# Single-instruction softplus for the Mamba time step on the Scalar engine, with the Vector step removed and the Scalar and GpSimd schedules reordered

A Trainium2 kernel in raw Bass, reviewed for correctness before it was run.

## The reference

~~~python
import numpy as np
import jax
import jax.numpy as jnp
def _softmax(x, axis=-1):
    return jax.nn.softmax(x, axis=axis)
def _gelu(x):
    return jax.nn.gelu(x, approximate=True)
def _silu(x):
    return jax.nn.silu(x)
def _sigmoid(x):
    return jax.nn.sigmoid(x)
def _layernorm(x, axis=-1, eps=1e-05):
    m = jnp.mean(x, axis=axis, keepdims=True)
    v = jnp.var(x, axis=axis, keepdims=True)
    return (x - m) / jnp.sqrt(v + eps)
def _scatter_add(tgt, idx, src, axis=0):
    return tgt.at[idx].add(src)
def _segment_sum(src, seg, n):
    return jax.ops.segment_sum(src, seg, n)
kernel_name = 'mk_conv_seq_d2_conv_nchw192_r2_2932e1'
def setup_inputs(seed: int=0):
    np.random.seed(seed)
    _w = jnp.asarray
    def _rec_inputs():
        import jax
        import jax.numpy as jnp
        _gk = jax.random.key(seed)
        x = -0.0002221 + 1 * jax.random.normal(jax.random.fold_in(_gk, 1), (8, 96, 64, 64), jnp.float32)
        return x
    x = _rec_inputs()
    def _L0_conv_setup():
        import jax, jax.numpy as jnp
        import numpy as np
        B, C, H, W = (8, 96, 64, 64)
        E, HID, TOP_K = (4, 192, 2)
        key = jax.random.key(seed)
        ks = jax.random.split(key, 5)
        sn = lambda k, sh, sc: jax.random.normal(k, sh, jnp.float32) * sc
        return {'x': jax.random.normal(ks[0], (B, C, H, W), jnp.float32), 'router_w': sn(ks[1], (E, C), C ** (-0.5)), 'router_b': jnp.zeros((E,), jnp.float32), 'fc1_w': sn(ks[2], (E, HID, C), C ** (-0.5)), 'fc1_b': jnp.zeros((E, HID), jnp.float32), 'fc2_w': sn(ks[3], (E, C, HID), HID ** (-0.5)), 'fc2_b': jnp.zeros((E, C), jnp.float32), 'scale': jnp.array([0.1], jnp.float32)}
    _L0_conv_all = _L0_conv_setup()
    _L0_conv_in = {k: v for k, v in _L0_conv_all.items() if k in ('router_w', 'router_b', 'fc1_w', 'fc1_b', 'fc2_w', 'fc2_b', 'scale')}
    del _L0_conv_all
    def _L1_conv_setup():
        import jax, jax.numpy as jnp
        import numpy as np
        D_MODEL = 96
        D_STATE = 16
        D_CONV = 4
        EXPAND = 2
        D_INNER = EXPAND * D_MODEL
        DT_RANK = (D_MODEL + 15) // 16
        B_SZ, H_IMG, W_IMG = (4, 32, 32)
        LN_EPS = 1e-05
        def _mamba(x, W_in, conv_w, conv_b, W_xproj, W_dt, b_dt, A_log, D, W_out):
            Bb, L, _ = x.shape
            xz = x @ W_in
            xr, z = jnp.split(xz, 2, axis=-1)
            xc = jnp.transpose(xr, (0, 2, 1))
            xc = jax.lax.conv_general_dilated(xc, conv_w[:, None, :], (1,), [(D_CONV - 1, 0)], dimension_numbers=('NCH', 'OIH', 'NCH'), feature_group_count=D_INNER)
            xr = jax.nn.silu(jnp.transpose(xc + conv_b[None, :, None], (0, 2, 1)))
            dbl = xr @ W_xproj
            dt = jax.nn.softplus(dbl[..., :DT_RANK] @ W_dt + b_dt)
            Bm = dbl[..., DT_RANK:DT_RANK + D_STATE]
            Cm = dbl[..., DT_RANK + D_STATE:]
            A = -jnp.exp(A_log)
            def step(h, inp):
                dt_t, B_t, C_t, x_t = inp
                h = jnp.exp(dt_t[:, :, None] * A) * h + (dt_t * x_t)[:, :, None] * B_t[:, None, :]
                y_t = jnp.einsum('ben,bn->be', h, C_t)
                return (h, y_t)
            h0 = jnp.zeros((Bb, D_INNER, D_STATE), x.dtype)
            xs = (dt.transpose(1, 0, 2), Bm.transpose(1, 0, 2), Cm.transpose(1, 0, 2), xr.transpose(1, 0, 2))
            _, ys = jax.lax.scan(step, h0, xs)
            y = ys.transpose(1, 0, 2) + xr * D
            y = y * jax.nn.silu(z)
            return y @ W_out
        key = jax.random.key(seed)
        ks = jax.random.split(key, 8)
        s = lambda k, shape, sc: jax.random.normal(k, shape, jnp.float32) * sc
        dt_bias = float(np.log(np.expm1(0.01)))
        return {'x': jax.random.normal(ks[0], (B_SZ, D_MODEL, H_IMG, W_IMG), jnp.float32), 'gamma': jnp.ones((D_MODEL,), jnp.float32), 'beta': jnp.zeros((D_MODEL,), jnp.float32), 'W_in': s(ks[1], (D_MODEL, 2 * D_INNER), 0.05), 'conv_w': s(ks[2], (D_INNER, D_CONV), 0.3), 'conv_b': jnp.zeros((D_INNER,), jnp.float32), 'W_xproj': s(ks[3], (D_INNER, DT_RANK + 2 * D_STATE), 0.05), 'W_dt': s(ks[4], (DT_RANK, D_INNER), 0.1), 'b_dt': jnp.full((D_INNER,), dt_bias, jnp.float32), 'A_log': jnp.log(jnp.tile(jnp.arange(1, D_STATE + 1, dtype=jnp.float32), (D_INNER, 1))), 'D': jnp.ones((D_INNER,), jnp.float32), 'W_out': s(ks[5], (D_INNER, D_MODEL), 0.05)}
    _L1_conv_all = _L1_conv_setup()
    _L1_conv_in = {k: v for k, v in _L1_conv_all.items() if k in ('gamma', 'beta', 'W_in', 'conv_w', 'conv_b', 'W_xproj', 'W_dt', 'b_dt', 'A_log', 'D', 'W_out')}
    del _L1_conv_all
    return {'x': x, 'L0_conv_router_w': _L0_conv_in['router_w'], 'L0_conv_router_b': _L0_conv_in['router_b'], 'L0_conv_fc1_w': _L0_conv_in['fc1_w'], 'L0_conv_fc1_b': _L0_conv_in['fc1_b'], 'L0_conv_fc2_w': _L0_conv_in['fc2_w'], 'L0_conv_fc2_b': _L0_conv_in['fc2_b'], 'L0_conv_scale': _L0_conv_in['scale'], 'L1_conv_gamma': _L1_conv_in['gamma'], 'L1_conv_beta': _L1_conv_in['beta'], 'L1_conv_W_in': _L1_conv_in['W_in'], 'L1_conv_conv_w': _L1_conv_in['conv_w'], 'L1_conv_conv_b': _L1_conv_in['conv_b'], 'L1_conv_W_xproj': _L1_conv_in['W_xproj'], 'L1_conv_W_dt': _L1_conv_in['W_dt'], 'L1_conv_b_dt': _L1_conv_in['b_dt'], 'L1_conv_A_log': _L1_conv_in['A_log'], 'L1_conv_D': _L1_conv_in['D'], 'L1_conv_W_out': _L1_conv_in['W_out']}
def reference(x, L0_conv_router_w, L0_conv_router_b, L0_conv_fc1_w, L0_conv_fc1_b, L0_conv_fc2_w, L0_conv_fc2_b, L0_conv_scale, L1_conv_gamma, L1_conv_beta, L1_conv_W_in, L1_conv_conv_w, L1_conv_conv_b, L1_conv_W_xproj, L1_conv_W_dt, L1_conv_b_dt, L1_conv_A_log, L1_conv_D, L1_conv_W_out):
    import jax
    import jax.numpy as jnp
    def _L0_conv_ref(x, router_w, router_b, fc1_w, fc1_b, fc2_w, fc2_b, scale):
        import jax, jax.numpy as jnp
        import numpy as np
        B, C, H, W = (8, 96, 64, 64)
        E, HID, TOP_K = (4, 192, 2)
        b, c, h, w = x.shape
        e = router_w.shape[0]
        tokens = jnp.transpose(x, (0, 2, 3, 1)).reshape(b, h * w, c)
        logits = tokens @ router_w.T + router_b
        topv, topi = jax.lax.top_k(logits, TOP_K)
        wts = jax.nn.softmax(topv, axis=-1)
        gates = jnp.sum(jax.nn.one_hot(topi, e, dtype=tokens.dtype) * wts[..., None], axis=-2)
        out = jnp.zeros_like(tokens)
        for ei in range(e):
            hid = jax.nn.gelu(tokens @ fc1_w[ei].T + fc1_b[ei], approximate=False)
            y_e = hid @ fc2_w[ei].T + fc2_b[ei]
            out = out + gates[..., ei:ei + 1] * y_e
        out = jnp.transpose(out.reshape(b, h, w, c), (0, 3, 1, 2))
        return x + scale[0] * out
    def _L1_conv_ref(x, gamma, beta, W_in, conv_w, conv_b, W_xproj, W_dt, b_dt, A_log, D, W_out):
        import jax, jax.numpy as jnp
        import numpy as np
        D_MODEL = 96
        D_STATE = 16
        D_CONV = 4
        EXPAND = 2
        D_INNER = EXPAND * D_MODEL
        DT_RANK = (D_MODEL + 15) // 16
        B_SZ, H_IMG, W_IMG = (4, 32, 32)
        LN_EPS = 1e-05
        def _mamba(x, W_in, conv_w, conv_b, W_xproj, W_dt, b_dt, A_log, D, W_out):
            Bb, L, _ = x.shape
            xz = x @ W_in
            xr, z = jnp.split(xz, 2, axis=-1)
            xc = jnp.transpose(xr, (0, 2, 1))
            xc = jax.lax.conv_general_dilated(xc, conv_w[:, None, :], (1,), [(D_CONV - 1, 0)], dimension_numbers=('NCH', 'OIH', 'NCH'), feature_group_count=D_INNER)
            xr = jax.nn.silu(jnp.transpose(xc + conv_b[None, :, None], (0, 2, 1)))
            dbl = xr @ W_xproj
            dt = jax.nn.softplus(dbl[..., :DT_RANK] @ W_dt + b_dt)
            Bm = dbl[..., DT_RANK:DT_RANK + D_STATE]
            Cm = dbl[..., DT_RANK + D_STATE:]
            A = -jnp.exp(A_log)
            def step(h, inp):
                dt_t, B_t, C_t, x_t = inp
                h = jnp.exp(dt_t[:, :, None] * A) * h + (dt_t * x_t)[:, :, None] * B_t[:, None, :]
                y_t = jnp.einsum('ben,bn->be', h, C_t)
                return (h, y_t)
            h0 = jnp.zeros((Bb, D_INNER, D_STATE), x.dtype)
            xs = (dt.transpose(1, 0, 2), Bm.transpose(1, 0, 2), Cm.transpose(1, 0, 2), xr.transpose(1, 0, 2))
            _, ys = jax.lax.scan(step, h0, xs)
            y = ys.transpose(1, 0, 2) + xr * D
            y = y * jax.nn.silu(z)
            return y @ W_out
        Bb, C, Hh, Ww = x.shape
        x_flat = x.reshape(Bb, C, Hh * Ww).transpose(0, 2, 1)
        mu = x_flat.mean(-1, keepdims=True)
        var = ((x_flat - mu) ** 2).mean(-1, keepdims=True)
        x_norm = (x_flat - mu) * jax.lax.rsqrt(var + LN_EPS) * gamma + beta
        x_in = jnp.concatenate([x_norm, x_norm[:, ::-1]], axis=0)
        out2 = _mamba(x_in, W_in, conv_w, conv_b, W_xproj, W_dt, b_dt, A_log, D, W_out)
        out_fwd, out_rev = (out2[:Bb], out2[Bb:, ::-1])
        out = (out_fwd + out_rev) * 0.5 + x_flat
        return out.transpose(0, 2, 1).reshape(Bb, C, Hh, Ww)
    def _gn(v, G=32, eps=1e-05):
        B_, C_, H_, W_ = v.shape
        g = v.reshape(B_, G, C_ // G, H_, W_)
        m = jnp.mean(g, axis=(2, 3, 4), keepdims=True)
        s = jnp.var(g, axis=(2, 3, 4), keepdims=True)
        return ((g - m) / jnp.sqrt(s + eps)).reshape(v.shape)
    def _ln_c(v, eps=1e-06):
        m = jnp.mean(v, axis=1, keepdims=True)
        s = jnp.var(v, axis=1, keepdims=True)
        return (v - m) / jnp.sqrt(s + eps)
    def _ln_t(v, eps=1e-05):
        m = jnp.mean(v, axis=-1, keepdims=True)
        s = jnp.var(v, axis=-1, keepdims=True)
        return (v - m) / jnp.sqrt(s + eps)
    def _to_tokens(v):
        B_, C_, H_, W_ = v.shape
        return v.reshape(B_, C_, H_ * W_).transpose(0, 2, 1)
    def _from_tokens(t, like):
        B_, C_, H_, W_ = like.shape
        return t.transpose(0, 2, 1).reshape(B_, C_, H_, W_)
    x = _L0_conv_ref(x, L0_conv_router_w, L0_conv_router_b, L0_conv_fc1_w, L0_conv_fc1_b, L0_conv_fc2_w, L0_conv_fc2_b, L0_conv_scale)
    x = _L1_conv_ref(x, L1_conv_gamma, L1_conv_beta, L1_conv_W_in, L1_conv_conv_w, L1_conv_conv_b, L1_conv_W_xproj, L1_conv_W_dt, L1_conv_b_dt, L1_conv_A_log, L1_conv_D, L1_conv_W_out)
    return x
_drawn_inputs = setup_inputs
def setup_inputs(seed=0):
    import zlib
    import numpy as np
    out = dict(_drawn_inputs(seed))
    spreads = {'L0_conv_router_b': (0.0, 0.8),
     'L0_conv_fc1_b': (0.0, 0.8),
     'L0_conv_fc2_b': (0.0, 0.8),
     'L1_conv_gamma': (1.0, 0.6),
     'L1_conv_beta': (0.0, 0.8),
     'L1_conv_conv_b': (0.0, 0.783),
     'L1_conv_b_dt': (-4.600165843963623, 0.6),
     'L1_conv_D': (1.0, 0.6)}
    factors = {'L1_conv_W_xproj': 8.0, 'L1_conv_W_dt': 8.0, 'L1_conv_A_log': 8.0}
    for name, (base, spread) in spreads.items():
        noise = np.random.default_rng([zlib.crc32(name.encode()), seed]).standard_normal(out[name].shape)
        drawn = base * np.exp(spread * noise) if base else spread * noise
        out[name] = jnp.asarray(drawn.astype(out[name].dtype))
    for name, factor in factors.items():
        out[name] = (out[name] * factor).astype(out[name].dtype)
    return out
~~~

## The kernel before

This version passed the check below.

Parts that the change does not touch are left out, as marked.

~~~python
import concourse.bass as bass
from concourse import mybir
from contextlib import ExitStack
import numpy as np
IMGS, C, PIX = 8, 96, 4096
E, HID = 4, 192
DI, NST, RANK, TAPS = 192, 16, 6, 4
P = 128
CH = 512
NCH = PIX // CH
NT = DI * NST // P
HT = E * HID // P
GRP = 32
DR = DI - P
BLK = IMGS * PIX // P
WIN = CH + 2 * (TAPS - 1)
PADW = PIX + 2 * (TAPS - 1)
BODIES = 2 * NCH
LN_EPS = 1e-5
BATCH = 4
NB = NT // BATCH
QUADS = NST // 4
GROUPS = DI // GRP
LOW = 2
HIGH = NB - LOW
SLOTS = 5
RING = 3
GATED = ((14, 15, 16), (14, 15, 17))
LEAD = 2
BC = 2 * NST
# ... lines 31 to 36 left out
HIGH_SLOTS = ((0, 1, 2, 0), (1, 2, 0, 1))
def slot(par, s):
    return 3 + s if s < LOW else HIGH_SLOTS[par][s - LOW]
def summed_before(par, s):
# ... lines 41 to 43 left out
    for b in range(s - 1, LOW - 1, -1):
        if HIGH_SLOTS[par][b - LOW] == mine:
            return True, b
    return False, max(b for b in range(LOW, NB) if HIGH_SLOTS[1 - par][b - LOW] == mine)
def selectors():
    perm = np.zeros((P, QUADS, P), np.float32)
# ... lines 50 to 65 left out
WB = 3
D_BANKS = [("D1", 1), ("D0", 2)]
# ... lines 68 to 82 left out
PB = 8
# ... lines 84 to 91 left out
ROUTED = ((1,), (2, 3), (4, 5), (6, 7), (), (), (), ())
def prologue_fills():
    out = router_fills(0)
    for j in range(NCH):
# ... lines 96 to 103 left out
        if j == 5:
            out += [("d0", name, bank) for name, bank in D_BANKS]
        if j == 7:
            out += [("d1", name, bank) for name, bank in D_BANKS]
# ... lines 108 to 119 left out
PROLOGUE = Prologue()
PRO = [PROLOGUE.fills[i] - count(D_BANKS, i) for i in range(WB)]
# ... lines 122 to 131 left out
PER_IMAGE = [sum(fills(run, i) for run in kinds()) for i in range(WB)]
# ... lines 133 to 163 left out
def moe_mamba(nc, A):
    f32, bf16 = mybir.dt.float32, mybir.dt.bfloat16
    ALU, ACT, AX = mybir.AluOpType, mybir.ActivationFunctionType, mybir.AxisListType
    ctx = ExitStack()
    with ctx:
        def sb(name, shape, dt=f32):
            return ctx.enter_context(nc.sbuf_tensor(name, shape, dt))
        def sem(name):
            return ctx.enter_context(nc.semaphore(name))
        def dram(name, shape):
            return nc.dram_tensor(name, shape, f32, kind="Internal").ap()
# ... lines 175 to 193 left out
        w_u = sb("w_u", [C + 1, TAPS, DI])
        cb = [sb("cb0", [P, 1]), sb("cb1", [DR, 1])]
        wx = [sb("wx0", [P, RANK + BC]), sb("wx1", [DR, RANK + BC])]
        wxT = sb("wxT", [RANK, DI])
        wdt = sb("wdt", [RANK, DI])
        w_d = [sb("wd0", [P, DI + BC]), sb("wd1", [DR + 1, DI + BC])]
        araw = sb("araw", [P, NT])
        amat = sb("amat", [P, NT])
# ... lines 202 to 212 left out
        EPS = konst[:, 0:1]
# ... lines 214 to 223 left out
        S = sb("S", [P, 3, CH])
# ... lines 225 to 229 left out
        X = sb("X", [P, SLOTS, BATCH, CH])
# ... lines 231 to 238 left out
        ps = [ctx.enter_context(nc.psum_tensor(f"ps{i}", [P, CH], f32)) for i in range(8)]
        p_a, p_b, p_y, p_w = ps[0:RING], ps[3], ps[4], ps[5:8]
        p_all = p_w + ps[0:5]
        x0 = X[0:C, 0:2, :, :]
        xi = (x0, bR[0:C], cR[0:C])
        def router_x(i):
            return xi[0] if i == 0 else xi[2 - i % 2]
        def strips(i):
            return lo[:, 2 * (i % 2):2 * (i % 2) + 2, :]
        def spread_of(t, w):
            return t.rearrange("p a t -> p (a t)")[:, 0:w * E].rearrange("p (b e) -> p b e", e=E)
        s_ld = sem("weights_loaded")
        s_ldm = sem("expert_weights_loaded")
        s_ldr = sem("router_weights_loaded")
        s_wr = sem("router_weights_cleared")
        s_moe = sem("expert_weights_ready")
        s_zero = sem("padding_ready")
        s_cst = sem("setup_vector")
        s_setup_act = sem("setup_scalar")
        s_ready = sem("setup_done")
        s_xl = [sem("router_x_loaded0"), sem("router_x_loaded1"), sem("router_x_loaded2")]
        s_gm = sem("gate_math")
        s_ge = sem("gate_exp")
        s_pad = sem("padding_stored")
        s_pr = [sem(f"work_bank{i}_ready") for i in range(PB)]
        s_pf = [sem(f"work_bank{i}_free") for i in range(PB)]
        s_sp = [sem("softplus_steps_high"), sem("softplus_steps_low")]
        s_dtx = [sem("dtx_high_ready"), sem("dtx_low_ready")]
        s_slo = sem("low_stored")
        s_shi = sem("high_stored")
        s_bc = sem("bc_copied")
        s_sbc = sem("bc_stored")
        s_lo = sem("low_replicated")
        s_hi = sem("high_replicated")
        s_b = sem("b_replicated")
        s_c = sem("c_replicated")
        s_pb = sem("b_in_psum")
        s_exp = sem("dA_ready")
        s_bl = sem("dBx_low_ready")
        s_bh = sem("dBx_high_ready")
        s_scan = sem("h_ready")
        s_seen = sem("batch_scanned")
        s_carry = sem("carry_ready")
        s_hc = sem("hC_ready")
        s_sum = sem("y_summed")
        s_ev = sem("y_evacuated")
        s_open = sem("y_bank_opened")
        s_seed = sem("y_seeded")
        s_xs = sem("x_seeded")
        s_fs = sem("residual_seeded")
        s_ys = [sem("forward_y_high_stored"), sem("forward_y_low_stored")]
        s_yl = [sem("forward_y_high_loaded"), sem("forward_y_low_loaded")]
        s_gelu = sem("gelu_done")
# ... lines 292 to 316 left out
        def _(sp):
# ... lines 318 to 320 left out
            for_experts = [
                (w1[:, :], A["w1T"]), (b1[:, :], A["b1"]), (ident[:, :], A["c_ident"]),
                (scl[:, :], A["scale"].partition_broadcast(P)), (rb[:, :], A["router_b"].partition_broadcast(P)),
                (hid[0:3 * E, 1, :], A["c_gate"][:, 0:CH]), (hid[0:3 * E, 2, 0:HT * P - CH], A["c_gate"][:, CH:HT * P]),
                (b2f[:, :], A["b2"]), (w2[:, :, :], A["w2T"]), (mean[:, :], A["c_mean"]),
            ]
            loads = [
                (w_in[:, :], A["w_in"]), (gam[:, :], A["gamma"]), (bet[:, :], A["beta"]),
                (cb[0][:, :], A["conv_b"][0:P, :]), (cb[1][:, :], A["conv_b"][P:DI, :]),
                (wx[0][:, :], A["w_x"][0:P, :]), (wx[1][:, :], A["w_x"][P:DI, :]), (wxT[:, :], A["w_xT"]),
                (wdt[:, :], A["w_dt"]), (w_d[1][DR:DR + 1, 0:DI], A["b_dt"].rearrange("c o -> o c")),
                (araw[:, :], A["a_log"]), (dvec[0][:, :], A["d"][0:P, :]), (dvec[1][0:DR, :], A["d"][P:DI, :]),
                (wo0[:, :], A["w_out"][0:P, :]), (wo1[:, :], A["w_out_low"]),
                (red[:, :], A["c_red"]), (mask[:, :], A["c_mask"]),
# ... lines 335 to 337 left out
            for credit in (s_x2s, s_xns, s_out, s_sbc, *s_ys):
                sp.sem_inc(credit, 16)
            for credit in (s_slo, s_shi):
                sp.sem_inc(credit, 32)
            sp.sem_inc(s_xp, 16 * (NCH - 1))
# ... lines 343 to 373 left out
            def store_low(b, par):
                wait_alone(s_dtx[1], b + 1)
                sp.dma_start(lo_d[par, 0:DR, :], S[0:DR, 2, :]).then_inc(s_slo, 16)
                sp.dma_start(lo_d[par, DR:P, :], bc[0:DR, :]).then_inc(s_slo, 16)
            def store_bc(b, par):
                wait_alone(s_bc, b + 1)
                sp.dma_start(bc_d[par, :, :], bc[DR:DR + BC, :]).then_inc(s_sbc, 16)
            def store_high(b, par):
                wait_alone(s_dtx[0], b + 1)
                for k in range(2):
                    sp.dma_start(hi_d[par, P * k:P * k + P, :], S[:, k, :]).then_inc(s_shi, 16)
            def load_b(b, par):
                wait_alone(s_sbc, b * 16 + 32)
# ... lines 387 to 395 left out
            def load_low(b, par):
                wait_alone(s_slo, b * 32 + 64)
                for k in range(4):
                    sp.dma_start(lo[GRP * k:GRP * k + GRP, :, :], lo_d[par, :, :].rearrange("(x c) t -> c x t", c=GRP)).then_inc(s_lo, 16)
            def load_high(b, par):
                wait_alone(s_shi, b * 32 + 64)
                for k in range(4):
                    sp.dma_start(hi[GRP * k:GRP * k + GRP, par, :, :], hi_d[par, :, :].rearrange("(x c) t -> c x t", c=GRP)).then_inc(s_hi, 16)
# ... lines 404 to 510 left out
        def _(pe):
# ... lines 512 to 550 left out
            def setup_products(u):
# ... lines 552 to 554 left out
                mm(out[:, 0:DI], wxT[:, 0:P], wdt[:, :], start=True, stop=True)
                ready(u, "SD", mm(out[0:DR, DI:2 * DI], wxT[:, P:DI], wdt[:, :], start=True, stop=True))
                out = begin(u, "SA")
                for q in range(QUADS):
# ... lines 559 to 581 left out
            def project(half, par, rev, u):
                out, a, m = begin(u, f"U{half}"), P * half, (P, DR)[half]
                for t in range(TAPS):
                    at = 2 * (TAPS - 1) - t if rev else t
# ... lines 586 to 591 left out
            def project_dt(par, x, u):
# ... lines 593 to 595 left out
                outs = begin(u, "D1"), begin(u, "D0")
                for out, name, a, m in ((outs[0], "D1", P, DR + BC), (outs[1], "D0", 0, P)):
                    mm(out[0:m, :], w_d[0][:, a:a + m], xr[0][:, par, :], start=True, stop=False)
                    ready(u, name, mm(out[0:m, :], w_d[1][:, a:a + m], xr[1][0:DR + 1, par, :], start=False, stop=True))
            def y_begin(low, n, first, f, par):
                pe.wait_ge(s_seed, n * 2 + (1 if low else 2))
# ... lines 602 to 632 left out
            for j in range(NCH):
# ... lines 634 to 668 left out
                if j == 5:
                    project_dt(0, by["u0"], by["d0"])
                if j == 7:
                    project_dt(1, by["u1"], by["d1"])
# ... lines 673 to 754 left out
        def _(act):
            A_ = nc.scalar.activation
# ... lines 757 to 759 left out
            def begin(u, name):
                bank, at = u.at[name]
                act.wait_ge(s_pr[bank], at + 1)
                return p_all[bank]
            def free(u, name, ins):
                ins.then_inc(s_pf[u.at[name][0]], 1)
            def main_tables():
                nc.scalar.preload_act_table_set("natural_log_exp_and_others")
            def copy_gates(u):
                free(u, "GT", A_(gT[:, :], begin(u, "GT")[0:3 * E, :], ACT.Copy))
            def gelu_tiles(u, tiles):
                for m in tiles:
                    free(u, f"H{m}", A_(hid[:, m, :], begin(u, f"H{m}")[:, :], ACT.Gelu, bias=b1[:, m:m + 1]))
            def gelu(u, tiles):
                gelu_tiles(u, tiles)
                main_tables()
            def copy_strips(i, u):
                for half in range(2):
                    free(u, f"RL{half}", A_(strips(i)[:, half, :], begin(u, f"RL{half}")[:, :], ACT.Copy))
            def gate_exp(k, first, end):
                eg = spread_of(yr1[:, :, :], BLK)[:, first * (PIX // P):end * (PIX // P), :]
                act.wait_ge(s_gm, k)
                A_(eg, eg, ACT.Exp).then_inc(s_ge, 1)
            def setup_copies(u):
                out = begin(u, "SB")
                free(u, "SB", A_(w_g[C:C + 1, :], out[0:1, 0:DI + 2 * P], ACT.Copy))
                out = begin(u, "SD")
                A_(w_d[0][:, 0:DI], out[:, 0:DI], ACT.Copy).then_inc(s_setup_act, 1)
                free(u, "SD", A_(w_d[1][0:DR, 0:DI], out[0:DR, DI:2 * DI], ACT.Copy))
            def copy_x2(u, pc):
                out = begin(u, "Y2")
                act.wait_ge(s_x2s, pc * 16 + 16)
                free(u, "Y2", A_(x2p[:, :], out[0:C, :], ACT.Copy))
            def ln_centred(u, pc):
                out = begin(u, "MU")
                act.wait_ge(s_xn, pc + 1)
                A_(sq[:, :], out[0:C, :], ACT.Square).then_inc(s_sqr, 1)
                free(u, "MU", A_(xc[:, :], out[0:C, :], ACT.Copy))
            def seed_x(v, pc):
                bank, at = v.at["Y2"]
                act.wait_ge(s_pf[bank], at + 1)
                act.wait_ge(s_xp, pc * 16)
                A_(p_w[bank][0:C, :], xp[:, :], ACT.Copy).then_inc(s_xs, 1)
            def seed_out(u, f):
                bank, at = u.at["OUT"]
                act.wait_ge(s_pf[bank], at + 1)
                act.wait_ge(s_xf, f * 16 + 16)
                A_(p_w[bank][0:C, :], xf[:, :], ACT.Copy).then_inc(s_fs, 1)
            def copy_out(u):
                free(u, "OUT", A_(xf[:, :], begin(u, "OUT")[0:C, :], ACT.Copy))
            def ln_rstd(u, pc):
                out = begin(u, "VAR")
                free(u, "VAR", A_(sq[:, :], out[0:C, :], ACT.Ln, bias=EPS[0:C, :]))
                bank, at = u.at["VAR"]
                act.wait_ge(s_pf[bank], at + 2)
                A_(sq[:, :], sq[:, :], ACT.Exp, scale=-0.5).then_inc(s_rs, 1)
            def silu_x(u, par):
                begin(u, "U1")
                for k, m in enumerate((P, DR)):
                    free(u, f"U{k}", A_(xr[k][0:m, par, :], begin(u, f"U{k}")[0:m, :], ACT.Silu, bias=cb[k][:, :]))
            def silu_z(u, zpar):
                for k, sz in ((1, sz1), (0, sz0)):
                    free(u, f"Z{k}", A_(sz[:, zpar, :], begin(u, f"Z{k}")[:, :], ACT.Silu))
            LOG = (S[:, 0, :], S[0:DR, 2, :])
            ROWS_OF = (P, DR)
            def softplus_start(k, u, b):
                act.wait_ge((s_shi, s_slo)[k], b * 32 + 32)
                A_(LOG[k], begin(u, f"D{k}")[0:ROWS_OF[k], :], ACT.Abs).then_inc(s_sp[k], 1)
                act.wait_ge(s_sp[k], b * 3 + 1)
                A_(LOG[k], LOG[k], ACT.Exp, scale=-1.0).then_inc(s_sp[k], 1)
            def softplus_log(k, b):
                act.wait_ge(s_sp[k], b * 3 + 2)
                A_(LOG[k], LOG[k], ACT.Ln, bias=1.0).then_inc(s_sp[k], 1)
            def copy_bc(u, b):
                act.wait_ge(s_sbc, b * 16 + 16)
                A_(bc[DR:DR + BC, :], p_w[u.at["D1"][0]][DR:DR + BC, :], ACT.Copy).then_inc(s_bc, 1)
            def copy_b(n, h, par):
                if h == 0:
                    act.wait_ge(s_b, n * 64 + 64)
                act.wait_ge(s_bh, n * HIGH + (h + 1))
                A_(p_b[:, :], bR[:, par, h, :], ACT.Copy).then_inc(s_pb, 1)
            def exp_dA(n, i, par):
                if i == 0:
                    act.wait_ge(s_lo, n * 64 + 64)
                if i == LOW * BATCH:
                    act.wait_ge(s_hi, n * 64 + 64)
                act.wait_ge(s_scan, n * NT + (i - RING + 1 + 8))
                _, group = tile(i)
                dt = lo[:, group - HIGH, :] if i < LOW * BATCH else hi[:, par, group, :]
                A_(p_a[i % RING][:, :], dt, ACT.Exp, scale=amat[:, column(i):column(i) + 1]).then_inc(s_exp, 1)
            def seed(n, low, par):
                act.wait_ge(s_ev, n * 2 + (2 if low else 3))
                A_(p_y[:, :], xr[low][:, par, :], ACT.Copy, scale=dvec[low][:, :]).then_inc(s_seed, 1)
            def evacuate(n, low, f):
                act.wait_ge(s_ys[low], f * 16 + 16)
                act.wait_ge(s_sum, n * NB + (NB + (LOW if low else NB)))
                A_(yf[:, low, :], p_y[:, :], ACT.Copy).then_inc(s_ev, 1)
            by = PROLOGUE.by
            copy_strips(0, by["r0"])
# ... lines 859 to 861 left out
            for j in range(NCH):
                u = by[f"p{j}"]
                if j > 0:
                    copy_x2(by[f"p{j - 1}"], j - 1)
                    copy_gates(u)
                gelu_tiles(u, range(2))
                if j > 0:
                    ln_centred(by[f"p{j - 1}"], j - 1)
                gelu_tiles(u, range(2, HT))
                if j == 1:
                    setup_copies(by["setup"])
                for i in ROUTED[j]:
                    copy_strips(i, by[f"r{i}"])
                if j == 0:
                    copy_gates(u)
                if j == 4:
                    for c in range(2):
                        silu_x(by[f"u{c}"], c)
                if j > 0:
                    main_tables()
                    ln_rstd(by[f"p{j - 1}"], j - 1)
                if j == 2:
                    act.wait_ge(s_gm, 2)
                    A_(amat[:, :], amat[:, :], ACT.Exp).then_inc(s_setup_act, 1)
                if j == 5:
                    gate_exp(3, 1, IMGS)
                    for k in (1, 0):
                        softplus_start(k, by["d0"], 0)
                        if k == 1:
                            copy_bc(by["d0"], 0)
                        softplus_log(k, 0)
            for i in range(LEAD):
                exp_dA(0, i, 0)
            for m in (HT - 2, HT - 1):
                bank, at = by[f"p{NCH - 1}"].at[f"G{m}"]
                act.wait_ge(s_pf[bank], at + 2)
            act.wait_ge(s_open, 1)
            def body(img, q, rev, odd, head, last, before, p0, u, even, ahead):
                n, pc = body_number(img, q, rev, odd), piece_number(img, q, rev)
                par, nxt = odd, 1 - odd
                nrev = (rev == 1) != (last and odd == 1)
                for i in range(NT):
                    if i + LEAD < NT:
                        exp_dA(n, i + LEAD, par)
                    else:
                        exp_dA(n + 1, i + LEAD - NT, nxt)
                    if i == 0:
                        if not odd:
                            seed_x(u, pc)
                        softplus_start(1, u, n + 1)
                    if i == 1:
                        copy_bc(u, n + 1)
                        softplus_log(1, n + 1)
                    if i == 2:
                        softplus_start(0, u, n + 1)
                    if i == 3:
                        softplus_log(0, n + 1)
                    if i == 5:
                        copy_b(n, 0, par)
                        if before == 0:
                            evacuate(n - 1, 0, img * NCH + (NCH - 1 if rev else q * 2 + odd - 1))
                            seed(n, 1, par)
                    if i == 6 and before != 0:
                        seed(n, 1, par)
                    if i == 6:
                        if before == 1:
                            seed_out(u, finished(img, q, rev, odd)[2])
                        if not odd:
                            copy_x2(u, pc - 1)
                    if i == 7 and not odd:
                        ln_centred(u, pc - 1)
                    if i == 8:
                        if before == 1:
                            copy_out(u)
                        copy_b(n, 1, par)
                    if i == 9 and not odd:
                        copy_gates(u)
                    if i == 10 and not odd:
                        ln_rstd(u, pc - 1)
                    if i == 11:
                        gelu(u, range(3, 6) if odd else range(3))
                    if i == 12:
                        copy_b(n, 2, par)
                    if i == 13 and not rev:
                        evacuate(n, 1, img * NCH + q * 2 + odd)
# ... lines 947 to 949 left out
                    if i == 16:
                        copy_b(n, 3, par)
                    if i == 19:
                        silu_x(u, par)
                        if nrev:
                            silu_z(u, nxt)
                        main_tables()
            bodies(act, body)
            act.wait_ge(s_tail, 1)
            A_(xf[:, :], p_b[0:C, :], ACT.Copy).then_inc(s_tail, 1)
        @block.vector
        def _(dve):
            V = nc.vector
            dve.sem_inc(s_scan, 8)
            step = [0]
            def link(ins):
                step[0] += 1
                ins.then_inc(s_cst, 1)
                dve.wait_ge(s_cst, step[0])
            def setup_experts():
                dve.wait_ge(s_ldm, 16 * N_EXPERT_LOADS)
                link(V.memset(konst[:, 0:1], LN_EPS))
                link(V.tensor_copy(gsel[:, 0:4, :], hid[0:3 * E, 1, :].rearrange("p (r c) -> p r c", r=4)))
# ... lines 973 to 980 left out
                link(V.tensor_tensor(centre[:, :], ident[0:C, 0:C], mean[:, :], ALU.subtract))
                dve.sem_inc(s_moe, 1)
                link(V.memset(hi[0:C + 1, 1, 0, 0:TAPS - 1], 0.0))
                link(V.memset(hi[0:1, 1, 2:4, :], 1.0))
                dve.sem_inc(s_zero, 1)
            def setup_scan():
                dve.wait_ge(s_ld, 16 * N_LOADS)
                link(V.tensor_scalar(w_g[0:C, :], w_in[:, :], gam[:, :], None, ALU.mult))
                link(V.tensor_scalar(wo0[:, :], wo0[:, :], 0.5, None, ALU.mult))
                link(V.tensor_scalar(wo1[:, :], wo1[:, :], 0.5, None, ALU.mult))
                link(V.memset(dvec[1][DR:P, :], 0.0))
                link(V.memset(w_d[1][DR:DR + 1, DI:DI + BC], 0.0))
                link(V.memset(xr[1][DR:P, :, :], 0.0))
                link(V.memset(xr[1][DR:DR + 1, :, :], 1.0))
                for k in range(2):
                    m = (P, DR)[k]
                    for half in range(2):
                        link(V.tensor_copy(w_d[k][0:m, DI + NST * half:DI + NST * half + NST].rearrange("p (k q) -> p k q", k=4),
                                           wx[k][:, RANK + NST * half:RANK + NST * half + NST].rearrange("p (q k) -> p k q", k=4)))
            def setup_products(u):
                spread = X[:, 3, 0, 0:QUADS * NT].rearrange("p (i c) -> p i c", c=4)
                out = begin(u, "SA")
                free(u, "SA", V.tensor_tensor(spread, out[:, 0:QUADS * NT].rearrange("p (i c) -> p i c", c=4),
                                              mask[:, :].unsqueeze(1).to_broadcast([P, NT, 4]), ALU.mult))
                bank, at = u.at["SA"]
                dve.wait_ge(s_pf[bank], at + 2)
                V.reduce_sum(amat[:, :], spread, AX.X).then_inc(s_gm, 1)
                bank, at = u.at["SB"]
                dve.wait_ge(s_pf[bank], at + 2)
                cw = hi[0:C + 1, 0, 0:2, :].rearrange("p a t -> p (a t)")[:, 0:TAPS * DI].rearrange("p (k c) -> p k c", k=TAPS)
                for k in range(TAPS):
# ... lines 1012 to 1014 left out
            def add_logits(i, u):
                blocks = lg[:, 32 * i:32 * i + 32, :].rearrange("p (h s b) e -> p h b s e", h=2, s=4)
                out = begin(u, "RT")
                for half in range(2):
                    ins = V.tensor_tensor(blocks[:, half], out[:, 64 * half:64 * half + 64].rearrange("p (b s e) -> p b s e", b=4, s=4),
                                          rb[:, :].unsqueeze(1).unsqueeze(1).to_broadcast([P, 4, 4, E]), ALU.add)
                    if half:
                        free(u, "RT", ins)
                bank, at = u.at["RT"]
                dve.wait_ge(s_pf[bank], at + 2)
            def ranks(first, end):
                at, n = slice(first * (PIX // P), end * (PIX // P)), (end - first) * (PIX // P)
                l, r, c = lg[:, at, :], rank[:, at, :], cmp_[:, at, :]
                link(V.memset(r, 0.0))
                for j in range(E):
                    lj = l[:, :, j:j + 1]
                    if j > 0:
                        link(V.tensor_tensor(c[:, :, 0:j], lj.to_broadcast([P, n, j]), l[:, :, 0:j], ALU.is_gt))
                        link(V.tensor_tensor(r[:, :, 0:j], r[:, :, 0:j], c[:, :, 0:j], ALU.add))
                    if j < E - 1:
                        k = E - 1 - j
                        link(V.tensor_tensor(c[:, :, j + 1:E], lj.to_broadcast([P, n, k]), l[:, :, j + 1:E], ALU.is_ge))
                        link(V.tensor_tensor(r[:, :, j + 1:E], r[:, :, j + 1:E], c[:, :, j + 1:E], ALU.add))
                link(V.tensor_scalar(r, r, 1.5, None, ALU.is_lt))
                link(V.reduce_max(mx[:, at], l, AX.X))
                V.tensor_tensor(eg[:, at, :], l, mx[:, at].unsqueeze(2).to_broadcast([P, n, E]), ALU.subtract).then_inc(s_gm, 1)
            def gates(k, first, end):
                at, n = slice(first * (PIX // P), end * (PIX // P)), (end - first) * (PIX // P)
                g, m, g3_ = gate[:, at, :], mx[:, at], g3[:, at, :]
                dve.wait_ge(s_ge, k)
                link(V.tensor_tensor(g, eg[:, at, :], rank[:, at, :], ALU.mult))
                link(V.reduce_sum(m, g, AX.X))
                link(V.reciprocal(m, m))
                link(V.tensor_tensor(g, g, m.unsqueeze(2).to_broadcast([P, n, E]), ALU.mult))
                link(V.tensor_copy(g3_[:, :, 0:E], g))
                link(V.tensor_tensor(g, g, g3_[:, :, 0:E], ALU.subtract))
                link(V.tensor_copy(g3_[:, :, E:2 * E], g))
                link(V.tensor_tensor(g3_[:, :, 2 * E:3 * E], g, g3_[:, :, E:2 * E], ALU.subtract))
            def begin(u, name):
                bank, at = u.at[name]
                dve.wait_ge(s_pr[bank], at + 1)
                return p_all[bank]
            def free(u, name, ins):
                ins.then_inc(s_pf[u.at[name][0]], 1)
            def gate_hidden(m, u):
                bank, at = u.at[f"H{m}"]
                dve.wait_ge(s_pf[bank], at + 2)
                free(u, f"G{m}", V.tensor_tensor(hid[:, m, :], begin(u, f"G{m}")[:, :], hid[:, m, :], ALU.mult))
            LOG = (S[:, 0, :], S[0:DR, 2, :])
            ROWS_OF = (P, DR)
            def make_dt(k, u, b):
                dve.wait_ge(s_sp[k], b * 3 + 3)
                free(u, f"D{k}", V.scalar_tensor_tensor(LOG[k], p_w[u.at[f"D{k}"][0]][0:ROWS_OF[k], :], 0.0, LOG[k],
                                                        op0=ALU.max, op1=ALU.add))
            def times_b(n, h, par):
                s = LOW + h
                if h == 0:
                    dve.wait_ge(s_hi, n * 64 + 64)
                dve.wait_ge(s_pb, n * HIGH + (h + 1))
                same, b = summed_before(par, s)
                dve.wait_ge(s_sum, n * NB + (NB * same + b + 1))
                V.tensor_tensor(X[:, slot(par, s), :, :], hi[:, par, HIGH:2 * HIGH, :],
                                p_b[:, :].unsqueeze(1).to_broadcast([P, BATCH, CH]), ALU.mult).then_inc(s_bh, 1)
            def scan(n, i, rev, par, head):
                s, j = divmod(i, BATCH)
                if j == 0:
                    if s < LOW:
                        dve.wait_ge(s_bl, n * LOW + (s + 1))
                    else:
                        dve.wait_ge(s_bh, n * HIGH + (s - LOW + 2))
                    if not head:
                        dve.wait_ge(s_carry, n * NB + (s + 2 - NB))
                dve.wait_ge(s_exp, n * NT + (i + 1))
                a, h = p_a[i % RING][:, :], X[:, slot(par, s), j, :]
                if rev:
                    a, h = a[:, ::-1], h[:, ::-1]
                V.tensor_tensor_scan(h, a, h, 0.0 if head else carry[:, i:i + 1], ALU.mult, ALU.add).then_inc(s_scan, 1)
            def gate_y(n, low, zpar):
                dve.wait_ge(s_sum, n * NB + (NB + (LOW if low else NB)))
                V.tensor_tensor(yr1[:, zpar, :] if low else yr0[:, :], p_y[:, :], (sz1 if low else sz0)[:, zpar, :], ALU.mult).then_inc(s_ev, 1)
            by = PROLOGUE.by
            setup_experts()
            add_logits(0, by["r0"])
            ranks(0, 1)
            gates(1, 0, 1)
            dve.sem_inc(s_ready, 1)
            for j in range(NCH):
                u = by[f"p{j}"]
                if j == 1:
                    setup_products(by["setup"])
                for i in ROUTED[j]:
                    add_logits(i, by[f"r{i}"])
                for m in range(HT):
                    gate_hidden(m, u)
                if j == 0:
                    setup_scan()
                if j == 2:
                    dve.wait_ge(s_setup_act, 2)
                    link(V.tensor_scalar(amat[:, :], amat[:, :], -1.0, None, ALU.mult))
                    dve.sem_inc(s_ready, 1)
                if j == 4:
                    ranks(1, IMGS)
                if j == 5:
                    gates(2, 1, IMGS)
                    dve.sem_inc(s_ready, 1)
                    for k in (1, 0):
                        make_dt(k, by["d0"], 0)
            def body(img, q, rev, odd, head, last, before, p0, u, even, ahead):
                fin = before == 1
                n, pc = body_number(img, q, rev, odd), piece_number(img, q, rev)
                par, nxt = odd, 1 - odd
                for i in range(NT):
                    if i == 4:
                        make_dt(1, u, n + 1)
                    if i == 6:
                        make_dt(0, u, n + 1)
                        if fin:
                            gate_y(n - 1, False, nxt)
                    if i == 13 and rev:
                        gate_y(n, True, par)
                    if i in GATED[odd]:
                        gate_hidden((3 if odd else 0) + GATED[odd].index(i), u)
                    if i in (7, 11, 15, 19):
                        times_b(n, i // 4 - 1, par)
                    scan(n, i, rev, par, head)
            bodies(dve, body)
            gate_y(IMGS * BODIES - 1, False, 1)
        @block.gpsimd
        def _(pool):
            G = nc.gpsimd
            pool.sem_inc(s_hc, 1)
            pool.sem_inc(s_xn, 1)
            pool.sem_inc(s_carry, 1)
            G.memset(wr[:, :], 0.0).then_inc(s_wr, 1)
            def normalise(pc):
                pool.wait_ge(s_rs, pc + 1)
                pool.wait_ge(s_xns, pc * 16 + 16)
                G.tensor_tensor(xnp[:, :], xc[:, :], sq[:, :], ALU.mult).then_inc(s_xn, 1)
            DT, DTX, ROWS_OF = (S[:, 0, :], S[0:DR, 2, :]), (S[:, 1, :], bc[0:DR, :]), (P, DR)
            def times_x(k, u, par):
                bank, at = u.at[f"D{k}"]
                pool.wait_ge(s_pf[bank], at + 2)
                G.tensor_tensor(DTX[k], DT[k], xr[k][0:ROWS_OF[k], par, :], ALU.mult).then_inc(s_dtx[k], 1)
            def quads(t, par, s):
                if s < LOW:
# ... lines 1160 to 1164 left out
            def times_b(n, s, par):
                if s == 0:
                    pool.wait_ge(s_lo, n * 64 + 64)
                    pool.wait_ge(s_b, n * 64 + 64)
                _, b = summed_before(par, s)
                pool.wait_ge(s_sum, n * NB + (b + 1))
                G.tensor_tensor(batch(par, s), lo[:, LOW:2 * LOW, :].unsqueeze(1).to_broadcast([P, 2, 2, CH]),
                                quads(bR, par, s), ALU.mult).then_inc(s_bl, 1)
            def times_c(n, s, par, rev):
                if s == 0:
                    pool.wait_ge(s_c, n * 64 + 64)
                pool.wait_ge(s_scan, n * NT + (BATCH * (s + 1) + 8))
                pool.sem_inc(s_seen, 1)
                G.tensor_copy(carry[:, BATCH * s:BATCH * s + BATCH], X[:, slot(par, s), :, 0 if rev else CH - 1]).then_inc(s_carry, 1)
                pool.wait_ge(s_carry, n * NB + (s + 2))
                G.tensor_tensor(batch(par, s), batch(par, s), quads(cR, par, s), ALU.mult).then_inc(s_hc, 1)
            for j in range(NCH - 1):
                if j == 5:
                    for k in (1, 0):
                        times_x(k, PROLOGUE.by["d0"], 0)
                normalise(j)
                if j == 5:
                    for s in range(LOW):
                        times_b(0, s, 0)
            def body(img, q, rev, odd, head, last, before, p0, u, even, ahead):
                n, pc = body_number(img, q, rev, odd), piece_number(img, q, rev)
                par, nxt = odd, 1 - odd
                times_x(1, u, nxt)
                times_c(n, 0, par, rev)
                times_x(0, u, nxt)
                times_c(n, 1, par, rev)
                times_c(n, 2, par, rev)
                times_b(n + 1, 0, nxt)
                if not odd:
                    normalise(pc - 1)
                times_c(n, 3, par, rev)
                times_b(n + 1, 1, nxt)
                times_c(n, 4, par, rev)
                times_c(n, 5, par, rev)
            bodies(pool, body)
N_LOADS, N_EXPERT_LOADS = 19, 10
def low_layout(rows, end):
    low = rows[end - DR:end]
    return np.concatenate([rows[:end - DR], low, low])
def kernel(**inputs):
    import concourse.bacc as _bacc
    from concourse.bass_utils import run_bass_kernel_spmd as _run
    a = {k: np.asarray(v) for k, v in inputs.items()}
    L0, L1 = "L0_conv_", "L1_conv_"
    laid = {
        "x": a["x"].reshape(IMGS, C, PIX),
        "w1T": a[L0 + "fc1_w"].transpose(2, 0, 1).reshape(C, E * HID),
        "w2T": a[L0 + "fc2_w"].transpose(0, 2, 1).reshape(HT, P, C).transpose(1, 0, 2),
        "b1": a[L0 + "fc1_b"].reshape(HT, P).T,
        "b2": np.tile(a[L0 + "fc2_b"], (3, 1)),
        "wrT": a[L0 + "router_w"].T,
        "router_b": a[L0 + "router_b"],
        "scale": a[L0 + "scale"],
        "w_in": low_layout(a[L1 + "W_in"].T, 2 * DI).T,
        "gamma": a[L1 + "gamma"][:, None],
# ... lines 1225 to 1239 left out
    for name, v in laid.items():
        v = np.ascontiguousarray(v)
        arrays[f"in_{name}"] = v
        A[name] = nc.dram_tensor(f"in_{name}", v.shape, mybir.dt.from_np(v.dtype), kind="ExternalInput").ap()
    A["out"] = nc.dram_tensor("out", [IMGS, C, PIX], mybir.dt.float32, kind="ExternalOutput").ap()
# ... lines 1245 to 1248 left out
~~~

## The change

The time step dt was built from Abs, Exp and Ln on the Scalar engine, followed by a max-and-add on the Vector engine, with two step semaphores between them. The new version computes it with one Softplus activation per half, read straight from the projection's PSUM bank, and that activation also frees the bank. Both halves run together at trip 5 of a body so that one table switch serves both. The first B broadcast and GpSimd's first C product are moved around that slot, and the Vector engine is relieved of two instructions per body.

~~~diff
--- before.py
+++ after.py
@@ -261,9 +261,8 @@
         s_ge = sem("gate_exp")
         s_pad = sem("padding_stored")
         s_pr = [sem(f"work_bank{i}_ready") for i in range(PB)]
         s_pf = [sem(f"work_bank{i}_free") for i in range(PB)]
-        s_sp = [sem("softplus_steps_high"), sem("softplus_steps_low")]
         s_dtx = [sem("dtx_high_ready"), sem("dtx_low_ready")]
         s_slo = sem("low_stored")
         s_shi = sem("high_stored")
         s_bc = sem("bc_copied")
@@ -819,18 +818,15 @@
                     free(u, f"U{k}", A_(xr[k][0:m, par, :], begin(u, f"U{k}")[0:m, :], ACT.Silu, bias=cb[k][:, :]))
             def silu_z(u, zpar):
                 for k, sz in ((1, sz1), (0, sz0)):
                     free(u, f"Z{k}", A_(sz[:, zpar, :], begin(u, f"Z{k}")[:, :], ACT.Silu))
-            LOG = (S[:, 0, :], S[0:DR, 2, :])
+            DT = (S[:, 0, :], S[0:DR, 2, :])
             ROWS_OF = (P, DR)
-            def softplus_start(k, u, b):
-                act.wait_ge((s_shi, s_slo)[k], b * 32 + 32)
-                A_(LOG[k], begin(u, f"D{k}")[0:ROWS_OF[k], :], ACT.Abs).then_inc(s_sp[k], 1)
-                act.wait_ge(s_sp[k], b * 3 + 1)
-                A_(LOG[k], LOG[k], ACT.Exp, scale=-1.0).then_inc(s_sp[k], 1)
-            def softplus_log(k, b):
-                act.wait_ge(s_sp[k], b * 3 + 2)
-                A_(LOG[k], LOG[k], ACT.Ln, bias=1.0).then_inc(s_sp[k], 1)
+            def softplus(u, b):
+                for k in (1, 0):
+                    act.wait_ge((s_shi, s_slo)[k], b * 32 + 32)
+                    free(u, f"D{k}", A_(DT[k], begin(u, f"D{k}")[0:ROWS_OF[k], :], ACT.Softplus))
+                main_tables()
             def copy_bc(u, b):
                 act.wait_ge(s_sbc, b * 16 + 16)
                 A_(bc[DR:DR + BC, :], p_w[u.at["D1"][0]][DR:DR + BC, :], ACT.Copy).then_inc(s_bc, 1)
             def copy_b(n, h, par):
@@ -884,13 +880,10 @@
                     act.wait_ge(s_gm, 2)
                     A_(amat[:, :], amat[:, :], ACT.Exp).then_inc(s_setup_act, 1)
                 if j == 5:
                     gate_exp(3, 1, IMGS)
-                    for k in (1, 0):
-                        softplus_start(k, by["d0"], 0)
-                        if k == 1:
-                            copy_bc(by["d0"], 0)
-                        softplus_log(k, 0)
+                    copy_bc(by["d0"], 0)
+                    softplus(by["d0"], 0)
             for i in range(LEAD):
                 exp_dA(0, i, 0)
             for m in (HT - 2, HT - 1):
                 bank, at = by[f"p{NCH - 1}"].at[f"G{m}"]
@@ -907,18 +900,15 @@
                         exp_dA(n + 1, i + LEAD - NT, nxt)
                     if i == 0:
                         if not odd:
                             seed_x(u, pc)
-                        softplus_start(1, u, n + 1)
                     if i == 1:
                         copy_bc(u, n + 1)
-                        softplus_log(1, n + 1)
-                    if i == 2:
-                        softplus_start(0, u, n + 1)
-                    if i == 3:
-                        softplus_log(0, n + 1)
+                    if i == 4:
+                        copy_b(n, 0, par)
                     if i == 5:
-                        copy_b(n, 0, par)
+                        softplus(u, n + 1)
+                    if i == 6:
                         if before == 0:
                             evacuate(n - 1, 0, img * NCH + (NCH - 1 if rev else q * 2 + odd - 1))
                             seed(n, 1, par)
                     if i == 6 and before != 0:
@@ -1059,14 +1049,8 @@
             def gate_hidden(m, u):
                 bank, at = u.at[f"H{m}"]
                 dve.wait_ge(s_pf[bank], at + 2)
                 free(u, f"G{m}", V.tensor_tensor(hid[:, m, :], begin(u, f"G{m}")[:, :], hid[:, m, :], ALU.mult))
-            LOG = (S[:, 0, :], S[0:DR, 2, :])
-            ROWS_OF = (P, DR)
-            def make_dt(k, u, b):
-                dve.wait_ge(s_sp[k], b * 3 + 3)
-                free(u, f"D{k}", V.scalar_tensor_tensor(LOG[k], p_w[u.at[f"D{k}"][0]][0:ROWS_OF[k], :], 0.0, LOG[k],
-                                                        op0=ALU.max, op1=ALU.add))
             def times_b(n, h, par):
                 s = LOW + h
                 if h == 0:
                     dve.wait_ge(s_hi, n * 64 + 64)
@@ -1116,19 +1100,14 @@
                     ranks(1, IMGS)
                 if j == 5:
                     gates(2, 1, IMGS)
                     dve.sem_inc(s_ready, 1)
-                    for k in (1, 0):
-                        make_dt(k, by["d0"], 0)
             def body(img, q, rev, odd, head, last, before, p0, u, even, ahead):
                 fin = before == 1
                 n, pc = body_number(img, q, rev, odd), piece_number(img, q, rev)
                 par, nxt = odd, 1 - odd
                 for i in range(NT):
-                    if i == 4:
-                        make_dt(1, u, n + 1)
                     if i == 6:
-                        make_dt(0, u, n + 1)
                         if fin:
                             gate_y(n - 1, False, nxt)
                     if i == 13 and rev:
                         gate_y(n, True, par)
@@ -1188,10 +1167,10 @@
                         times_b(0, s, 0)
             def body(img, q, rev, odd, head, last, before, p0, u, even, ahead):
                 n, pc = body_number(img, q, rev, odd), piece_number(img, q, rev)
                 par, nxt = odd, 1 - odd
+                times_c(n, 0, par, rev)
                 times_x(1, u, nxt)
-                times_c(n, 0, par, rev)
                 times_x(0, u, nxt)
                 times_c(n, 1, par, rev)
                 times_c(n, 2, par, rev)
                 times_b(n + 1, 0, nxt)
~~~

## The check

The check is the build for the chip, then a run in the instruction-level simulator with its race detector on. The run must end, and the outputs must be finite and agree with the reference within bounds. The ways it can end:

A. it passes
B. a data race: two accesses to the same memory (SBUF, PSUM or DRAM) that nothing orders, a PSUM bank conflict among them
C. a semaphore race: a wait that different increments can meet, or an increment or clear that is not ordered with a wait and can change what the wait sees
D. deadlock or hang: instructions wait on each other for ever, whether the build finds the cycle, the simulator stops, or the run times out
E. NaN or inf turns up in an output or on the way
F. wrong values: finite, but they differ from the reference by more than the check allows
G. a read of memory that was never written or still holds another tile's data, or an access out of bounds
H. the build refuses the kernel: no space, an operand or instruction that the hardware rules do not allow, or a check of the builder such as low-precision accumulation
I. the chip stops the program with an error

## The review, before the run

**Bank credits.** `make_dt` used to free `D1` and `D0` once each. Now `free(u, f"D{k}", A_(DT[k], begin(...), ACT.Softplus))` frees each once. `times_x` still waits `s_pf[bank]` for `at + 2`, so the counts hold and GpSimd reads DT only after Softplus has completed. `s_sp` has no user left.

**Reuse of S.** Softplus overwrites `S[:, 0, :]` and `S[0:DR, 2, :]`. It first waits `s_shi` or `s_slo` for `b * 32 + 32`. With the initial credit of 32 and 32 per body, this means the stores of body b-1 have landed. Safe.

**Reuse of bc.** `copy_bc` writes `bc[DR:DR + BC]` after `s_sbc >= b * 16 + 16`, so the previous store is done. This wait protects only the destination.

**Source of copy_bc.** It reads `p_w[u.at["D1"][0]][DR:DR + BC, :]` directly, with no `begin` and no wait on `s_pr`. In the old code `softplus_start(1, ...)` always ran earlier on the same queue, and its `begin(u, "D1")` supplied the wait for the matmul. In the new code both calls to `copy_bc` come before `softplus`, where the first `begin(u, "D1")` now sits.

- Prologue, j = 5: Scalar's earlier visible waits are the H tiles of p5, Y2, MU and VAR of p4, and `s_gm >= 3` from `ranks(1, IMGS)`. The `s_sbc >= 16` wait is met by the credit `sp` posts at the start. `project_dt(0, ...)` is traced late in the PE's j = 5 trip, and its `D1` matmuls write rows 0 to `DR + BC` = 96 of bank 1. None of the waits above follows that write. Scalar can read rows 64 to 95 before or during the write, or while an earlier fill occupies the bank.
- Body, i = 1: `D1` for n+1 is projected after `silu_x` at i = 19 of body n-1. Before `copy_bc`, Scalar runs `exp_dA(n, 2)` and `exp_dA(n, 3)`, which wait on scans. Even bodies also run `seed_x`, which waits on the Y2 bank's previous free and on `s_xp`. No visible wait here names the D1 fill. Timing may make the read late, but no visible semaphore orders it.

The Trainium skill's PSUM page says a PE write and a Scalar read of one bank and quadrant at the same time is a collision. Its overview says engines synchronise only through semaphores. Scalar's later wait, inside Softplus, cannot protect an earlier read. The other side is covered: the bank's next fill waits for the free that Softplus posts after `copy_bc`.

**Deadlock.** At i = 5 Scalar has issued `exp_dA(n, 7)`, which needs scan 4. Scans 0 to 4 need no GpSimd product of this body. GpSimd's `times_c(n, 0)` needs scans 0 to 3, and `times_x` then needs the trip-5 Softplus. `copy_b(n, 0)` at i = 4 precedes Vector's `times_b` at i = 7. `evacuate` and `seed` at i = 6 keep their order. The remaining doubt is whether `load_c(n)` precedes `store_low(n + 1)` on the sync queue, which is not shown; double buffering by `par` makes that likely.

**Vector.** Removing `make_dt` takes away no visible wait that a scan, a gate or `times_b` relies on.

**Tables and numerics.** `main_tables()` follows Softplus, as it does Gelu and Silu. The set count stays small. The function is mathematically the same as the old chain. Whether the build and simulator support `ACT.Softplus` is a small unknown.

**Least trusted place:** `copy_bc(by["d0"], 0)` before `softplus(by["d0"], 0)`. Stale B and C would also corrupt values, but the unordered PSUM access should be reported first.

A 0.05, B 0.75, C 0.02, D 0.04, E 0.01, F 0.03, G 0.02, H 0.07, I 0.01

Forecast: B

## The result

The version failed with a data race.

~~~text
PsumBankConflict: PSUM bank conflict (core 0): Activation READ(ps6) and the earlier PE WRITE(ps6) both use PSUM bank 6, partitions 64-95, and nothing orders them: the earlier instruction is PE instruction #303 and engine Activation is only synchronized with PE instructions through #301. Two engines may not access one 2048-byte PSUM bank within the same 32-partition quadrant at the same time, reads included and whether or not their bytes overlap (here partitions 0-95 on PE and 64-95 on Activation): the bank is one single-ported RAM per partition and the hardware does not arbitrate. On trn2 the NEFF runs to completion and NRT reports TRAINIUM_NC_ERROR_TYPE_PSUM_COLLISION (NRT_EXEC_COMPLETED_WITH_ERR, code 1004), a colliding read can return corrupted data and a colliding Activation or DVE write is mostly dropped; measured for every pairing of a PE write, an Activation read or write and a DVE read or write in one block, clean across quadrants and across banks. Order the two with a semaphore wait, or put them on different banks. (neuron-cc's scheduler fences such pairs, in a pass concourse does not run; Tile serializes the accesses to each PSUM bank.)
Prior Instruction I-3183 :  PE Matmult out=[dt.float32@ps6_set:[[512, 96], [1, 512]]] in=[dt.float32@xr1_set:[[1024, 65], [1, 512]], dt.float32@wd1_set+128:[[224, 65], [1, 96]]] start_tensor_calc=False stop_tensor_calc=True tile_size=(128, 128) tile_position=(0, 0)  update:S[work_bank1_ready]++1
Current Instruction I-6865 : ACT Activation wait:S[bc_stored]>=16 out=[dt.float32@bc_set+32768:[[512, 32], [1, 512]]] in=[dt.float32@ps6_set+32768:[[512, 32], [1, 512]], 0, 1, 0] func=ActivationFunctionType.Copy  update:S[bc_copied]++1
~~~

## The repair

A later version passed the same check. Against the failing version:

~~~diff
--- before.py
+++ after.py
@@ -822,19 +822,19 @@
             DT = (S[:, 0, :], S[0:DR, 2, :])
             ROWS_OF = (P, DR)
             def softplus(u, b):
                 for k in (1, 0):
                     act.wait_ge((s_shi, s_slo)[k], b * 32 + 32)
                     free(u, f"D{k}", A_(DT[k], begin(u, f"D{k}")[0:ROWS_OF[k], :], ACT.Softplus))
                 main_tables()
             def copy_bc(u, b):
                 act.wait_ge(s_sbc, b * 16 + 16)
-                A_(bc[DR:DR + BC, :], p_w[u.at["D1"][0]][DR:DR + BC, :], ACT.Copy).then_inc(s_bc, 1)
+                A_(bc[DR:DR + BC, :], begin(u, "D1")[DR:DR + BC, :], ACT.Copy).then_inc(s_bc, 1)
             def copy_b(n, h, par):
                 if h == 0:
                     act.wait_ge(s_b, n * 64 + 64)
                 act.wait_ge(s_bh, n * HIGH + (h + 1))
                 A_(p_b[:, :], bR[:, par, h, :], ACT.Copy).then_inc(s_pb, 1)
             def exp_dA(n, i, par):
                 if i == 0:
                     act.wait_ge(s_lo, n * 64 + 64)
                 if i == LOW * BATCH:
~~~

## Why

The fault is the order of two calls together with the way `copy_bc` names its source. It reads `p_w[u.at["D1"][0]][DR:DR + BC, :]` directly. Its only wait is `act.wait_ge(s_sbc, b * 16 + 16)`, which protects the destination `bc` and says nothing about the matmul that fills the bank.

In the passing version the missing wait came from a neighbour. `softplus_start(1, ...)` ran earlier on the Scalar queue at both call sites, and its `begin(u, f"D{k}")` waited on `s_pr` for the `D1` fill. The change moved that `begin` into `softplus`, which now runs after `copy_bc`: directly after it at j = 5, and at i = 5 against i = 1 in a body.

The message can be matched to the prologue call.

- The Activation waits for `S[bc_stored]>=16`. Since `b * 16 + 16` equals 16 only for b = 0, this is `copy_bc(by["d0"], 0)`. The credit `sp.sem_inc(credit, 16)` already meets that wait.
- Its input is `ps6_set+32768:[[512, 32], [1, 512]]`. The offset is 64 × 512, so it covers 32 rows from partition 64, which is `DR:DR + BC`.
- The matmul writes 96 partitions of `ps6`, which is `DR + BC`. It uses 65 rows of `xr1` and the weights at `wd1_set+128`. This is the second `D1` product in `project_dt`, with `a` = P = 128. `p_w = ps[5:8]`, so `ps6` is work bank 1, the bank `D_BANKS` gives to `D1`.
- That matmul carries `S[work_bank1_ready]++1`. Scalar had not waited for that increment, so it was synchronised with PE only through #301, while the write is #303.

The repair replaces the direct index with `begin(u, "D1")[DR:DR + BC, :]`. `begin` runs `act.wait_ge(s_pr[bank], at + 1)` and returns `p_all[bank]`. Because `p_all = p_w + ps[0:5]`, `p_all[1]` is the same `ps6`. The bytes read are unchanged and the wait is the whole effect.

This cures the fault. The wait is for the last matmul of the fill, and the later free of the bank still comes from Softplus, behind `copy_bc` on the Scalar queue. Because the wait sits inside `copy_bc`, it covers the body call as well as the prologue call.

The repair is that one line, and the repaired version passed. So the use of `ACT.Softplus`, the removal of `make_dt` and `s_sp`, the shifted trips of `copy_b`, `evacuate` and `seed`, and the swapped `times_c` and `times_x` did not fail this check.

The evidence does not settle three things. The message names one conflict, so it does not show whether the body call at i = 1 would also have been reported. It does not show what #301 is or which wait reached it. It does not show whether the values copied here would have been stale.

## On a chip

Yes, harm is possible on a chip. The PSUM page of the Trainium skill reports that a TensorE write and a ScalarE read of one bank and quadrant raise a collision when they overlap, and that the read mostly returns wrong data. The code also lets the copy run before the matmul and take old bytes as B and C; how the timing would fall on a chip is not shown.

## The review in hindsight

The review was right. The deciding step was: "In the old code `softplus_start(1, ...)` always ran earlier on the same queue, and its `begin(u, "D1")` supplied the wait for the matmul." From there it noted that both calls to `copy_bc` now come before the first `begin(u, "D1")`. It also saw that the `s_sbc >= 16` wait is met by an initial credit.

It named `copy_bc(by["d0"], 0)` as the least trusted place, and the tool reported that call, with the rows and bank the review gave. It also kept stale values apart from the unordered access and chose the letter that would be reported first. Its suspicion of the body call at i = 1 is neither confirmed nor refuted by the run, though the repair guards that call too. Its list of Scalar's earlier waits in the prologue trip is incomplete: it leaves out the `GT` wait in `copy_gates` and the `s_x2s` and `s_xn` waits. The message, with Scalar synchronised with PE only through #301, shows that none of them ordered the read.

## What to carry to other kernels

When an instruction is moved or replaced on an engine's queue, list the semaphore waits it performed and check which later instructions on that queue relied on them. An access that indexes a shared PSUM bank directly, with no wait of its own for the producer, depends on some earlier wait on its queue, and so on its position in the code. Put the wait for the producer inside the function that reads the bank, and remember that a wait guarding the destination does not order the source.
